# Reordering the shared step schedule: gather groups interleaved with the one-hot tables, gram split into halves, MLP split into three stages

A Trainium2 kernel in raw Bass, reviewed for correctness before it was run.

## The reference

~~~python
import numpy as np
import jax
import jax.numpy as jnp
def _softmax(x, axis=-1):
    return jax.nn.softmax(x, axis=axis)
def _gelu(x):
    return jax.nn.gelu(x, approximate=True)
def _silu(x):
    return jax.nn.silu(x)
def _sigmoid(x):
    return jax.nn.sigmoid(x)
def _layernorm(x, axis=-1, eps=1e-05):
    m = jnp.mean(x, axis=axis, keepdims=True)
    v = jnp.var(x, axis=axis, keepdims=True)
    return (x - m) / jnp.sqrt(v + eps)
def _scatter_add(tgt, idx, src, axis=0):
    return tgt.at[idx].add(src)
def _segment_sum(src, seg, n):
    return jax.ops.segment_sum(src, seg, n)
kernel_name = 'mk_dlrm_tower_d1_rec_r8_812003'
def setup_inputs(seed: int=0):
    np.random.seed(seed)
    _w = jnp.asarray
    def _rec_inputs():
        import jax
        import jax.numpy as jnp
        _tk = jax.random.key(seed)
        ids = jnp.stack([jax.random.randint(jax.random.fold_in(_tk, 200 + f), (512,), 0, v, jnp.int32) for f, v in enumerate([1000, 1000, 12500, 125000, 1000, 1250, 12500, 1000, 12500, 12500, 1250, 12500, 1000, 1250, 1250, 1000, 1000, 12500, 12500, 1250, 1250, 12500, 1250, 1000, 1000, 1250])], axis=1)
        tbl_0 = 0.05 * jax.random.normal(jax.random.fold_in(_tk, 500 + 0), (1000, 128), jnp.float32)
        tbl_1 = 0.05 * jax.random.normal(jax.random.fold_in(_tk, 500 + 1), (1000, 128), jnp.float32)
        tbl_2 = 0.05 * jax.random.normal(jax.random.fold_in(_tk, 500 + 2), (12500, 128), jnp.float32)
        tbl_3 = 0.05 * jax.random.normal(jax.random.fold_in(_tk, 500 + 3), (125000, 128), jnp.float32)
        tbl_4 = 0.05 * jax.random.normal(jax.random.fold_in(_tk, 500 + 4), (1000, 128), jnp.float32)
        tbl_5 = 0.05 * jax.random.normal(jax.random.fold_in(_tk, 500 + 5), (1250, 128), jnp.float32)
        tbl_6 = 0.05 * jax.random.normal(jax.random.fold_in(_tk, 500 + 6), (12500, 128), jnp.float32)
        tbl_7 = 0.05 * jax.random.normal(jax.random.fold_in(_tk, 500 + 7), (1000, 128), jnp.float32)
        tbl_8 = 0.05 * jax.random.normal(jax.random.fold_in(_tk, 500 + 8), (12500, 128), jnp.float32)
        tbl_9 = 0.05 * jax.random.normal(jax.random.fold_in(_tk, 500 + 9), (12500, 128), jnp.float32)
        tbl_10 = 0.05 * jax.random.normal(jax.random.fold_in(_tk, 500 + 10), (1250, 128), jnp.float32)
        tbl_11 = 0.05 * jax.random.normal(jax.random.fold_in(_tk, 500 + 11), (12500, 128), jnp.float32)
        tbl_12 = 0.05 * jax.random.normal(jax.random.fold_in(_tk, 500 + 12), (1000, 128), jnp.float32)
        tbl_13 = 0.05 * jax.random.normal(jax.random.fold_in(_tk, 500 + 13), (1250, 128), jnp.float32)
        tbl_14 = 0.05 * jax.random.normal(jax.random.fold_in(_tk, 500 + 14), (1250, 128), jnp.float32)
        tbl_15 = 0.05 * jax.random.normal(jax.random.fold_in(_tk, 500 + 15), (1000, 128), jnp.float32)
        tbl_16 = 0.05 * jax.random.normal(jax.random.fold_in(_tk, 500 + 16), (1000, 128), jnp.float32)
        tbl_17 = 0.05 * jax.random.normal(jax.random.fold_in(_tk, 500 + 17), (12500, 128), jnp.float32)
        tbl_18 = 0.05 * jax.random.normal(jax.random.fold_in(_tk, 500 + 18), (12500, 128), jnp.float32)
        tbl_19 = 0.05 * jax.random.normal(jax.random.fold_in(_tk, 500 + 19), (1250, 128), jnp.float32)
        tbl_20 = 0.05 * jax.random.normal(jax.random.fold_in(_tk, 500 + 20), (1250, 128), jnp.float32)
        tbl_21 = 0.05 * jax.random.normal(jax.random.fold_in(_tk, 500 + 21), (12500, 128), jnp.float32)
        tbl_22 = 0.05 * jax.random.normal(jax.random.fold_in(_tk, 500 + 22), (1250, 128), jnp.float32)
        tbl_23 = 0.05 * jax.random.normal(jax.random.fold_in(_tk, 500 + 23), (1000, 128), jnp.float32)
        tbl_24 = 0.05 * jax.random.normal(jax.random.fold_in(_tk, 500 + 24), (1000, 128), jnp.float32)
        tbl_25 = 0.05 * jax.random.normal(jax.random.fold_in(_tk, 500 + 25), (1250, 128), jnp.float32)
        _rk = jax.random.fold_in(_tk, 7)
        r_dense_features = 7.22013e-05 + 1.00017 * jax.random.normal(jax.random.fold_in(_rk, 101), (512, 128), jnp.float32)
        W_top1 = 0.0456912 * jax.random.normal(jax.random.fold_in(_tk, 801), (479, 512), jnp.float32)
        W_top2 = 0.0441942 * jax.random.normal(jax.random.fold_in(_tk, 802), (512, 256), jnp.float32)
        W_top3 = 0.0625 * jax.random.normal(jax.random.fold_in(_tk, 803), (256, 1), jnp.float32)
        b_top1 = jnp.zeros((512,), jnp.float32)
        b_top2 = jnp.zeros((256,), jnp.float32)
        return (r_dense_features, ids, tbl_0, tbl_1, tbl_2, tbl_3, tbl_4, tbl_5, tbl_6, tbl_7, tbl_8, tbl_9, tbl_10, tbl_11, tbl_12, tbl_13, tbl_14, tbl_15, tbl_16, tbl_17, tbl_18, tbl_19, tbl_20, tbl_21, tbl_22, tbl_23, tbl_24, tbl_25, W_top1, b_top1, W_top2, b_top2, W_top3)
    r_dense_features, ids, tbl_0, tbl_1, tbl_2, tbl_3, tbl_4, tbl_5, tbl_6, tbl_7, tbl_8, tbl_9, tbl_10, tbl_11, tbl_12, tbl_13, tbl_14, tbl_15, tbl_16, tbl_17, tbl_18, tbl_19, tbl_20, tbl_21, tbl_22, tbl_23, tbl_24, tbl_25, W_top1, b_top1, W_top2, b_top2, W_top3 = _rec_inputs()
    def _L0_rec_setup():
        import jax, jax.numpy as jnp
        import numpy as np
        FEATURE_NUM = 27
        key = jax.random.key(seed)
        k1, k2 = jax.random.split(key)
        B, N, D = (8192, FEATURE_NUM - 1, 128)
        dense_features = jax.random.normal(k1, (B, D), dtype=jnp.float32)
        sparse_features = jax.random.normal(k2, (B, N, D), dtype=jnp.float32)
        return {'dense_features': dense_features, 'sparse_features': sparse_features}
    _L0_rec_all = _L0_rec_setup()
    _L0_rec_in = {k: v for k, v in _L0_rec_all.items() if k in ()}
    del _L0_rec_all
    return {'r_dense_features': r_dense_features, 'ids': ids, 'tbl_0': tbl_0, 'tbl_1': tbl_1, 'tbl_2': tbl_2, 'tbl_3': tbl_3, 'tbl_4': tbl_4, 'tbl_5': tbl_5, 'tbl_6': tbl_6, 'tbl_7': tbl_7, 'tbl_8': tbl_8, 'tbl_9': tbl_9, 'tbl_10': tbl_10, 'tbl_11': tbl_11, 'tbl_12': tbl_12, 'tbl_13': tbl_13, 'tbl_14': tbl_14, 'tbl_15': tbl_15, 'tbl_16': tbl_16, 'tbl_17': tbl_17, 'tbl_18': tbl_18, 'tbl_19': tbl_19, 'tbl_20': tbl_20, 'tbl_21': tbl_21, 'tbl_22': tbl_22, 'tbl_23': tbl_23, 'tbl_24': tbl_24, 'tbl_25': tbl_25, 'W_top1': W_top1, 'b_top1': b_top1, 'W_top2': W_top2, 'b_top2': b_top2, 'W_top3': W_top3}
def reference(r_dense_features, ids, tbl_0, tbl_1, tbl_2, tbl_3, tbl_4, tbl_5, tbl_6, tbl_7, tbl_8, tbl_9, tbl_10, tbl_11, tbl_12, tbl_13, tbl_14, tbl_15, tbl_16, tbl_17, tbl_18, tbl_19, tbl_20, tbl_21, tbl_22, tbl_23, tbl_24, tbl_25, W_top1, b_top1, W_top2, b_top2, W_top3):
    import jax
    import jax.numpy as jnp
    def _L0_rec_ref(dense_features, sparse_features):
        import jax, jax.numpy as jnp
        import numpy as np
        FEATURE_NUM = 27
        combined = jnp.concatenate([dense_features[:, None, :], sparse_features], axis=1)
        interactions = jnp.einsum('bfd,bgd->bfg', combined, combined)
        iu, ju = jnp.triu_indices(FEATURE_NUM, k=1)
        return interactions[:, iu, ju]
    e = jnp.stack([tbl_0[ids[:, 0]], tbl_1[ids[:, 1]], tbl_2[ids[:, 2]], tbl_3[ids[:, 3]], tbl_4[ids[:, 4]], tbl_5[ids[:, 5]], tbl_6[ids[:, 6]], tbl_7[ids[:, 7]], tbl_8[ids[:, 8]], tbl_9[ids[:, 9]], tbl_10[ids[:, 10]], tbl_11[ids[:, 11]], tbl_12[ids[:, 12]], tbl_13[ids[:, 13]], tbl_14[ids[:, 14]], tbl_15[ids[:, 15]], tbl_16[ids[:, 16]], tbl_17[ids[:, 17]], tbl_18[ids[:, 18]], tbl_19[ids[:, 19]], tbl_20[ids[:, 20]], tbl_21[ids[:, 21]], tbl_22[ids[:, 22]], tbl_23[ids[:, 23]], tbl_24[ids[:, 24]], tbl_25[ids[:, 25]]], axis=1)
    z = _L0_rec_ref(r_dense_features, e)
    z = z.reshape(z.shape[0], -1)
    h = jnp.concatenate([z, r_dense_features], axis=1)
    h = jnp.maximum(h @ W_top1 + b_top1, 0.0)
    h = jnp.maximum(h @ W_top2 + b_top2, 0.0)
    y = h @ W_top3
    return y
_drawn_inputs = setup_inputs
def setup_inputs(seed=0):
    import zlib
    import numpy as np
    out = dict(_drawn_inputs(seed))
    spreads = {'b_top1': (0.0, 0.1), 'b_top2': (0.0, 0.1)}
    factors = {}
    for name, (base, spread) in spreads.items():
        noise = np.random.default_rng([zlib.crc32(name.encode()), seed]).standard_normal(out[name].shape)
        drawn = base * np.exp(spread * noise) if base else spread * noise
        out[name] = jnp.asarray(drawn.astype(out[name].dtype))
    for name, factor in factors.items():
        out[name] = (out[name] * factor).astype(out[name].dtype)
    return out
~~~

## The kernel before

This version passed the check below.

~~~python
import concourse.bass as bass
from concourse import mybir
from contextlib import ExitStack
P = 128
D = 128
TILES = 4
NF = 27
SLOTS = (NF - 1) // 2
NPAIR = NF * SLOTS
ZC = 3
ZP = NPAIR // ZC
H1, H2 = 512, 256
N1, N2 = H1 // P, H2 // P
QUADS = 4
QG = P // QUADS
HALVES = 2
GH = QG // HALVES
TR = 125
ROWS = [1000, 1000, 12500, 125000, 1000, 1250, 12500, 1000, 12500, 12500, 1250, 12500, 1000, 1250,
        1250, 1000, 1000, 12500, 12500, 1250, 1250, 12500, 1250, 1000, 1000, 1250]
N_ONEHOT = 9
ONEHOT = sorted(range(len(ROWS)), key=lambda f: ROWS[f])[:N_ONEHOT]
GATHERED = [f for f in range(len(ROWS)) if f not in ONEHOT]
ORDER = [0] + [1 + f for f in ONEHOT + GATHERED]
GRP = 4
GROUPS = [GATHERED[i:i + GRP] for i in range(0, len(GATHERED), GRP)]
KMAX = max(ROWS[f] for f in ONEHOT) // TR
KH = KMAX // 2
TB = 3
RING = 2
OHB = 4
C_ID = 0
C_ROW = C_ID + P
C_NEG = C_ROW + 18
C_FAR = C_NEG + 18
C_LAST = C_FAR + SLOTS
C_END = C_LAST + SLOTS
def row_at(k, row, base):
    at = base + (0 if k == 8 else 8) + row
    return slice(at, at + 1)
def partner(k, i):
    if i == k:
        return NF - 1
    return k if k < i <= k + SLOTS else k + SLOTS
def build(nc, dense, ids, ids_rows, tables, consts, w1z, w1d, b1, w2, b2, w3, z_dram, out):
    f32, f32r, i32 = mybir.dt.float32, mybir.dt.float32r, mybir.dt.int32
    ALU, ACT = mybir.AluOpType, mybir.ActivationFunctionType
    steps, early = [("dense",)], N_ONEHOT - len(GROUPS)
    for j in range(N_ONEHOT):
        steps.append(("onehot", j))
        if j >= early:
            steps.append(("group", 0, j - early))
    steps.append(("gram", 0))
    for t in range(1, TILES):
        steps += [("group", t, g) for g in range(len(GROUPS))] + [("gram", t), ("mlp", t - 1)]
    steps.append(("mlp", TILES - 1))
    moves = [s for s in steps if s[0] in ("dense", "onehot", "group")]
    by_dve = [n for n, s in enumerate(moves) if s[0] == "group" and s[2] % 2 == 0]
    with ExitStack() as ctx:
        def sb(name, shape, dt=f32):
            return ctx.enter_context(nc.sbuf_tensor(name, shape, dt))
        def sem(name):
            return ctx.enter_context(nc.semaphore(name))
        ids_sb = sb("ids_sb", [P, TILES, len(ROWS)], i32)
        const_sb = sb("const_sb", [P, C_END])
        dense_sb = sb("dense_sb", [P, TILES, D])
        dense_t = sb("dense_t", [D, TILES, P])
        emb = sb("emb", [P, TILES, len(GATHERED), D])
        cols = sb("cols", [D, TILES, P, NF])
        ids_row = sb("ids_row", [P, TB, TILES * P], i32)
        table = sb("table", [TR, TB, KMAX, D])
        table_hi = sb("table_hi", [TR, 2, KMAX, D], f32r)
        table_lo = sb("table_lo", [TR, 2, KMAX, D], f32r)
        onehot = sb("onehot", [TR, OHB, KH, TILES * P], f32r)
        distance = sb("distance", [TR, 2, TILES * P])
        z = sb("z", [P, 2, SLOTS, QG])
        zt = sb("zt", [P, 2, ZC, P])
        w1z_sb = sb("w1z_sb", [P, ZC, H1])
        w1d_sb = sb("w1d_sb", [D, H1])
        w2_sb = sb("w2_sb", [P, N1, H2])
        b2_sb = sb("b2_sb", [P, N2])
        w3_sb = sb("w3_sb", [P, N2])
        h1 = sb("h1", [P, N1, P])
        h2 = sb("h2", [P, N2, P])
        y_sb = sb("y_sb", [P, TILES])
        def bank(name):
            return ctx.enter_context(nc.psum_tensor(name, [P, 512], f32))
        ring = [bank(f"ring{i}") for i in range(RING)]
        gram = [bank(f"gram{i}") for i in range(HALVES)]
        h1_ps = [bank(f"h1_ps{i}") for i in range(2)]
        h2_ps = [bank(f"h2_ps{i}") for i in range(N2)]
        ident = const_sb[:, C_ID:C_ID + P]
        s_ids, s_const, s_dense, s_w1, s_w2 = map(sem, ("s_ids", "s_const", "s_dense", "s_w1", "s_w2"))
        s_gather = [[sem(f"s_gather{t}_{g}") for g in range(len(GROUPS))] for t in range(TILES)]
        s_table = [sem(f"s_table{i}") for i in range(TB)]
        s_idrow = [sem(f"s_idrow{i}") for i in range(TB)]
        s_hi, s_lo, s_oh = sem("s_hi"), sem("s_lo"), sem("s_oh")
        s_dist, s_oha = sem("s_dist"), sem("s_oha")
        s_ohused = sem("s_ohused")
        s_full = sem("s_full")
        s_act, s_dve = sem("s_act"), sem("s_dve")
        s_clear = sem("s_clear")
        s_ones = sem("s_ones")
        s_gram = sem("s_gram")
        s_near, s_far, s_z = sem("s_near"), sem("s_far"), sem("s_z")
        s_store = [sem(f"s_store{i}") for i in range(2)]
        s_zt = [sem(f"s_zt{i}") for i in range(2)]
        s_h1m, s_h1 = sem("s_h1m"), sem("s_h1")
        s_h1d = sem("s_h1d")
        s_h2m, s_h2, s_h2d = sem("s_h2m"), sem("s_h2"), sem("s_h2d")
        s_ym, s_y, s_out = sem("s_ym"), sem("s_y"), sem("s_out")
        def empties(n):
            if n in by_dve:
                return s_dve, by_dve.index(n) + 1
            return s_act, n + 1 - len([m for m in by_dve if m < n])
        def filled(n):
            if moves[n][0] == "onehot":
                return s_ohused, 2 * (moves[n][1] + 1)
            return s_full, len([m for m in moves[:n + 1] if m[0] != "onehot"])
        def ktiles(j):
            return ROWS[ONEHOT[j]] // TR
        def column_out(n):
            s = moves[n]
            if s[0] == "group":
                at = 1 + N_ONEHOT + GRP * s[2]
                return cols[:, s[1], :, at:at + len(GROUPS[s[2]])].rearrange("d p f -> d f p")
            return cols[:, :, :, 0 if s[0] == "dense" else 1 + s[1]]
        def column_in(n):
            s = moves[n]
            if s[0] == "group":
                k = len(GROUPS[s[2]])
                return ring[n % RING][:, 0:k * P].rearrange("d (f p) -> d f p", p=P)
            return ring[n % RING][:, :].rearrange("d (t p) -> d t p", p=P)
        def z_rows(t):
            return z_dram[t].rearrange("(k i) (q g) -> q i k g", i=NF, q=QUADS)
        block = ctx.enter_context(nc.Block())
        @block.sync
        def _(sp):
            def load_table(j):
                k = ktiles(j)
                if j >= TB:
                    sp.wait_ge(s_lo, j - TB + 1)
                    sp.wait_ge(s_oh, 2 * (j - TB + 1))
                    sp.wait_ge(s_oha, 2 * (j - TB + 1))
                sp.dma_start(ids_row[:, j % TB, :],
                             ids_rows[ONEHOT[j]:ONEHOT[j] + 1, :].to_broadcast([P, TILES * P])
                             ).then_inc(s_idrow[j % TB], 16)
                rows = tables[ONEHOT[j]].rearrange("(p k) d -> p k d", k=k)
                for a, b in ((0, TR // 16 * 16), (TR // 16 * 16, TR)):
                    sp.dma_start(table[a:b, j % TB, 0:k, :], rows[a:b]).then_inc(s_table[j % TB], 16)
            for j in range(N_ONEHOT // 2):
                load_table(j)
            sp.dma_start(w1z_sb[0:ZP, :, :], w1z).then_inc(s_w1, 16)
            sp.dma_start(w1z_sb[ZP:ZP + 1, 0, :], b1).then_inc(s_w1, 16)
            sp.dma_start(w1d_sb[:], w1d).then_inc(s_w1, 16)
            sp.dma_start(w2_sb[:], w2.rearrange("(k p) n -> p k n", p=P)).then_inc(s_w2, 16)
            sp.dma_start(b2_sb[:], b2).then_inc(s_w2, 16)
            sp.dma_start(w3_sb[:], w3).then_inc(s_w2, 16)
            for j in range(N_ONEHOT // 2, N_ONEHOT):
                load_table(j)
            sp.wait_ge(s_ones, 1)
            for t in range(TILES):
                sp.wait_ge(s_z, HALVES * (t + 1))
                for q in (range(QUADS) if t < TILES - 1 else range(QUADS // 2)):
                    sp.dma_start(z_rows(t)[q], z[32 * q:32 * q + NF, t % 2]).then_inc(s_store[t % 2], 16)
                sp.wait_ge(s_store[t % 2], 16 * QUADS * (t // 2 + 1))
                if t >= 2:
                    sp.wait_ge(s_h1m, 2 * (t - 1))
                sp.dma_start(zt[0:ZP, t % 2], z_dram[t].rearrange("(c p) b -> p c b", p=ZP)
                             ).then_inc(s_zt[t % 2], 16)
            sp.wait_ge(s_y, TILES)
            sp.dma_start(out.rearrange("(p t) o -> p (t o)", t=TILES), y_sb[:]).then_inc(s_out, 16)
            sp.wait_ge(s_out, 16)
        @block.gpsimd
        def _(pool):
            pool.wait_ge(s_ids, 16)
            for t in range(TILES):
                for n, f in enumerate(GATHERED):
                    nc.gpsimd.indirect_dma_start(
                        emb[:, t, n, :], None, tables[f],
                        bass.IndirectOffsetOnAxis(ap=ids_sb[:, t, f:f + 1], axis=0),
                    ).then_inc(s_gather[t][n // GRP], 16)
        @block.tensor
        def _(pe):
            n = 0
            def claim():
                if n >= RING:
                    pe.wait_ge(*empties(n - RING))
            pe.wait_ge(s_const, 16)
            for s in steps:
                if s[0] == "dense":
                    pe.wait_ge(s_dense, 16)
                    for t in range(TILES):
                        last = nc.tensor.transpose(ring[0][:, t * P:(t + 1) * P], dense_sb[:, t, :], ident)
                    last.then_inc(s_full, 1)
                    n += 1
                elif s[0] == "onehot":
                    j, k = s[1], ktiles(s[1])
                    claim()
                    pe.wait_ge(s_hi, j + 1)
                    pe.wait_ge(s_lo, j + 1)
                    for half in range(2):
                        pe.wait_ge(s_oh, 2 * j + half + 1)
                        for c in range(k // 2):
                            if c == k // 2 - 1:
                                pe.wait_ge(s_oha, 2 * j + half + 1)
                            row = half * (k // 2) + c
                            for part in (table_hi, table_lo):
                                last = nc.tensor.matmul(
                                    ring[n % RING][:, :], part[:, j % 2, row, :],
                                    onehot[:, (2 * j + half) % OHB, c, :],
                                    start=(row == 0 and part is table_hi),
                                    stop=(row == k - 1 and part is table_lo))
                        if half == 0:
                            last.then_inc(s_ohused, 1)
                    last.then_inc(s_ohused, 1)
                    n += 1
                elif s[0] == "group":
                    _, t, g = s
                    claim()
                    pe.wait_ge(s_gather[t][g], 16 * len(GROUPS[g]))
                    for i in range(len(GROUPS[g])):
                        last = nc.tensor.transpose(ring[n % RING][:, i * P:(i + 1) * P],
                                                   emb[:, t, GRP * g + i, :], ident)
                    last.then_inc(s_full, 1)
                    n += 1
                elif s[0] == "gram":
                    t = s[1]
                    at = max(m for m in range(len(moves)) if moves[m][:2] == ("group", t))
                    for engine in (True, False):
                        pe.wait_ge(*empties(max(m for m in range(at + 1) if (m in by_dve) == engine)))
                    if t == 0:
                        pe.wait_ge(s_clear, 1)
                    for half in range(HALVES):
                        if t:
                            pe.wait_ge(s_z, HALVES * (t - 1) + half + 1)
                        for g in range(GH):
                            for q in range(QUADS):
                                x = cols[:, t, QG * q + GH * half + g, :]
                                last = nc.tensor.matmul(
                                    gram[half][32 * q:32 * q + NF, NF * g:NF * (g + 1)], x, x,
                                    start=True, stop=True, tile_position=(0, 32 * q))
                        last.then_inc(s_gram, 1)
                else:
                    t = s[1]
                    if t == 0:
                        pe.wait_ge(s_w1, 48)
                        pe.wait_ge(s_w2, 48)
                    if t:
                        pe.wait_ge(s_h1, t)
                        pe.wait_ge(s_h1d, t)
                    for m in range(N1):
                        o = h1_ps[m // 2][:, (m % 2) * P:(m % 2 + 1) * P]
                        nc.tensor.matmul(o, w1d_sb[:, m * P:(m + 1) * P], dense_t[:, t, :],
                                         start=(m % 2 == 0), stop=False, skip_group_check=True)
                    pe.wait_ge(s_zt[t % 2], 16 * (t // 2 + 1))
                    for m in range(N1):
                        o = h1_ps[m // 2][:, (m % 2) * P:(m % 2 + 1) * P]
                        for c in range(ZC):
                            k = ZP + 1 if c == 0 else ZP
                            last = nc.tensor.matmul(o, w1z_sb[0:k, c, m * P:(m + 1) * P],
                                                    zt[0:k, t % 2, c, :], start=False,
                                                    stop=(c == ZC - 1), skip_group_check=True)
                        if m % 2:
                            last.then_inc(s_h1m, 1)
                    for m in range(N2):
                        if m == 0 and t:
                            pe.wait_ge(s_h2, t)
                            pe.wait_ge(s_h2d, t)
                            pe.wait_ge(s_y, t)
                        for c in range(N1):
                            if m == 0 and c == 0:
                                pe.wait_ge(s_h1, t + 1)
                            if m == 0 and c == 2:
                                pe.wait_ge(s_h1d, t + 1)
                            last = nc.tensor.matmul(h2_ps[m][:, 0:P], w2_sb[:, c, m * P:(m + 1) * P],
                                                    h1[:, c, :], start=(c == 0), stop=(c == N1 - 1))
                        last.then_inc(s_h2m, 1)
                    for m in range(N2):
                        pe.wait_ge(*((s_h2, t + 1) if m == 0 else (s_h2d, t + 1)))
                        last = nc.tensor.matmul(h2_ps[0][:, P:P + 1], h2[:, m, :], w3_sb[:, m:m + 1],
                                                start=(m == 0), stop=(m == N2 - 1))
                    last.then_inc(s_ym, 1)
        @block.scalar
        def _(act):
            act.dma_start(ids_sb[:], ids).then_inc(s_ids, 16)
            act.dma_start(const_sb[:], consts).then_inc(s_const, 16)
            act.dma_start(dense_sb[:], dense.rearrange("(p t) d -> p t d", t=TILES)).then_inc(s_dense, 16)
            def share(j):
                k = ktiles(j)
                act.wait_ge(s_idrow[j % TB], 16 * (j // TB + 1))
                if j:
                    act.wait_ge(s_oha, 2 * j)
                for half in range(2):
                    row = (half + 1) * (k // 2) - 1
                    nc.scalar.activation(distance[:, half, :], ids_row[0:TR, j % TB, :], ACT.Abs,
                                         bias=const_sb[0:TR, row_at(k, row, C_NEG)]).then_inc(s_dist, 1)
                for half in range(2):
                    h = 2 * j + half
                    if h >= OHB:
                        act.wait_ge(s_ohused, h - OHB + 1)
                    act.wait_ge(s_dist, h + 1)
                    nc.scalar.activation(onehot[:, h % OHB, k // 2 - 1, :], distance[:, half, :], ACT.Relu,
                                         bias=1.0, scale=-1.0).then_inc(s_oha, 1)
            def part_hi(j):
                act.wait_ge(s_table[j % TB], 32 * (j // TB + 1))
                if j >= 2:
                    act.wait_ge(s_ohused, 2 * (j - 1))
                nc.scalar.activation(table_hi[:, j % 2, 0:ktiles(j), :], table[:, j % TB, 0:ktiles(j), :],
                                     ACT.Copy).then_inc(s_hi, 1)
            part_hi(0)
            act.wait_ge(s_const, 16)
            share(0)
            n = 0
            for s in steps:
                if s in moves:
                    if s[0] == "dense":
                        act.wait_ge(s_full, n + 1)
                        nc.scalar.activation(dense_t[:], column_in(n), ACT.Copy)
                    if s[0] == "onehot" and s[1] + 1 < N_ONEHOT:
                        part_hi(s[1] + 1)
                        share(s[1] + 1)
                    if n not in by_dve:
                        act.wait_ge(*filled(n))
                        nc.scalar.activation(column_out(n), column_in(n), ACT.Copy).then_inc(s_act, 1)
                    n += 1
                elif s == ("gram", TILES - 1):
                    act.wait_ge(s_z, HALVES * TILES)
                    for q in range(QUADS // 2, QUADS):
                        act.dma_start(z_rows(s[1])[q], z[32 * q:32 * q + NF, s[1] % 2]).then_inc(s_store[s[1] % 2], 16)
                elif s[0] == "mlp":
                    t = s[1]
                    act.wait_ge(s_h1m, 2 * t + 1)
                    if t:
                        act.wait_ge(s_h2m, N2 * t)
                    nc.scalar.activation(h1[:, 0:2, :], h1_ps[0][:, 0:2 * P].rearrange("p (m b) -> p m b", b=P),
                                         ACT.Relu).then_inc(s_h1, 1)
                    act.wait_ge(s_h2m, N2 * t + 1)
                    if t:
                        act.wait_ge(s_ym, t)
                    nc.scalar.activation(h2[:, 0, :], h2_ps[0][:, 0:P], ACT.Relu,
                                         bias=b2_sb[:, 0:1]).then_inc(s_h2, 1)
        @block.vector
        def _(dve):
            for half in range(HALVES):
                last = nc.vector.memset(gram[half][:, :], 0.0)
            last.then_inc(s_clear, 1)
            nc.vector.memset(zt[96:P, :, :, :], 1.0).then_inc(s_ones, 1)
            dve.wait_ge(s_const, 16)
            def prepare(j):
                k = ktiles(j)
                dve.wait_ge(s_table[j % TB], 32 * (j // TB + 1))
                dve.wait_ge(s_hi, j + 1)
                if j >= 2:
                    dve.wait_ge(s_ohused, 2 * (j - 1))
                nc.vector.tensor_tensor(table_lo[:, j % 2, 0:k, :], table[:, j % TB, 0:k, :],
                                        table_hi[:, j % 2, 0:k, :].bitcast(f32),
                                        ALU.subtract).then_inc(s_lo, 1)
                dve.wait_ge(s_idrow[j % TB], 16 * (j // TB + 1))
                for half in range(2):
                    h = 2 * j + half
                    if h >= OHB:
                        dve.wait_ge(s_ohused, h - OHB + 1)
                    for c in range(k // 2 - 1):
                        row = half * (k // 2) + c
                        last = nc.vector.tensor_scalar(
                            onehot[:, h % OHB, c, :], ids_row[0:TR, j % TB, :],
                            const_sb[0:TR, row_at(k, row, C_ROW)], None, ALU.is_equal)
                    last.then_inc(s_oh, 1)
            prepare(0)
            n = 0
            for s in steps:
                if s[0] == "onehot" and s[1] + 1 < N_ONEHOT:
                    prepare(s[1] + 1)
                if s in moves:
                    if n in by_dve:
                        dve.wait_ge(*filled(n))
                        nc.vector.tensor_copy(column_out(n), column_in(n)).then_inc(s_dve, 1)
                    n += 1
                elif s[0] == "gram":
                    t = s[1]
                    if t >= 2:
                        dve.wait_ge(s_store[t % 2], 16 * QUADS * (t // 2))
                    for half in range(HALVES):
                        dve.wait_ge(s_gram, HALVES * t + half + 1)
                        g = gram[half][:, 0:GH * NF].rearrange("p (g j) -> p j g", j=NF)
                        o = z[:, t % 2, :, GH * half:GH * (half + 1)]
                        nc.vector.tensor_copy(o, g[:, 0:SLOTS, :]).then_inc(s_near, 1)
                        dve.wait_ge(s_near, HALVES * t + half + 1)
                        nc.vector.copy_predicated(
                            o, const_sb[:, C_FAR:C_FAR + SLOTS].bitcast(i32).unsqueeze(2).to_broadcast([P, SLOTS, GH]),
                            g[:, SLOTS:2 * SLOTS, :]).then_inc(s_far, 1)
                        dve.wait_ge(s_far, HALVES * t + half + 1)
                        nc.vector.copy_predicated(
                            o, const_sb[:, C_LAST:C_LAST + SLOTS].bitcast(i32).unsqueeze(2).to_broadcast([P, SLOTS, GH]),
                            g[:, NF - 1:NF, :].to_broadcast([P, SLOTS, GH])).then_inc(s_z, 1)
                elif s[0] == "mlp":
                    t = s[1]
                    dve.wait_ge(s_h1m, 2 * t + 2)
                    if t:
                        dve.wait_ge(s_h2m, N2 * t)
                    nc.vector.tensor_scalar(h1[:, 2:4, :], h1_ps[1][:, 0:2 * P].rearrange("p (m b) -> p m b", b=P),
                                            0.0, None, ALU.max).then_inc(s_h1d, 1)
                    dve.wait_ge(s_h2m, N2 * t + 2)
                    if t:
                        dve.wait_ge(s_ym, t)
                    nc.vector.tensor_scalar(h2[:, 1, :], h2_ps[1][:, 0:P], b2_sb[:, 1:2], 0.0,
                                            ALU.add, ALU.max).then_inc(s_h2d, 1)
                    dve.wait_ge(s_ym, t + 1)
                    nc.vector.tensor_copy(y_sb[:, t:t + 1], h2_ps[0][:, P:P + 1]).then_inc(s_y, 1)
def kernel(**inputs):
    import numpy as np
    import concourse.bacc as bacc
    from concourse.bass_utils import run_bass_kernel_spmd
    nc = bacc.Bacc("TRN2", target_bir_lowering=False, num_devices=1)
    arrays = {}
    def given(name, a):
        arrays[name] = a = np.ascontiguousarray(a)
        return nc.dram_tensor(name, a.shape, mybir.dt.from_np(a.dtype), kind="ExternalInput").ap()
    ids = np.asarray(inputs["ids"]).reshape(P, TILES, len(ROWS))
    w1 = np.asarray(inputs["W_top1"])
    iu, ju = np.triu_indices(NF, k=1)
    row_of = {(int(a), int(b)): r for r, (a, b) in enumerate(zip(iu, ju))}
    pair_rows = []
    consts = np.zeros((P, C_END), np.float32)
    consts[:, C_ID:C_ID + P] = np.eye(P)
    rows = np.concatenate([np.arange(P * k).reshape(P, k) for k in (8, 10)], axis=1)
    consts[:, C_ROW:C_ROW + 18] = rows
    consts[:, C_NEG:C_NEG + 18] = -rows
    for k in range(SLOTS):
        for i in range(NF):
            j = partner(k, i)
            a, b = sorted((ORDER[i], ORDER[j]))
            pair_rows.append(row_of[a, b])
            at = {k: None, k + SLOTS: C_FAR, NF - 1: C_LAST}[j] if i != k else C_LAST
            if at is not None:
                consts[i::32, at + k] = 1.0
    args = [
        given("dense", inputs["r_dense_features"]),
        given("ids", ids),
        given("ids_rows", ids.transpose(2, 1, 0).reshape(len(ROWS), TILES * P)),
        [given(f"tbl_{f}", inputs[f"tbl_{f}"]) for f in range(len(ROWS))],
        given("consts", consts),
        given("w1z", w1[pair_rows].reshape(ZC, ZP, H1).transpose(1, 0, 2)),
        given("w1d", w1[NPAIR:]),
        given("b1", np.asarray(inputs["b_top1"]).reshape(1, H1)),
        given("w2", inputs["W_top2"]),
        given("b2", np.asarray(inputs["b_top2"]).reshape(N2, P).T),
        given("w3", np.asarray(inputs["W_top3"]).reshape(N2, P).T),
        nc.dram_tensor("z_dram", (TILES, NPAIR, P), mybir.dt.float32, kind="Internal").ap(),
        nc.dram_tensor("y", (TILES * P, 1), mybir.dt.float32, kind="ExternalOutput").ap(),
    ]
    build(nc, *args)
    r = run_bass_kernel_spmd(nc, [arrays], core_ids=[0])
    return r.results[0]["y"]
~~~

## The change

The change rebuilds the static `steps` list that the tensor, scalar and vector engines all walk. Gathered groups are placed between the one-hot tables at the rate at which the gathers are expected to land (`GATHERS_PER_TABLE, GATHERS_AHEAD = 3.3, 4`), so groups of tile 1 are already transposed while the last tables are being looked up. Each gram becomes two steps, one per half, and each MLP becomes `mlp1`, `mlp2` and `mlp3`. Transposes or another tile's work can then fill the time an engine would spend waiting on its peers.

~~~diff
--- before.py
+++ after.py
@@ -27,8 +27,9 @@
 KMAX = max(ROWS[f] for f in ONEHOT) // TR
 KH = KMAX // 2
 TB = 3
 RING = 2
+GATHERS_PER_TABLE, GATHERS_AHEAD = 3.3, 4
 OHB = 4
 C_ID = 0
 C_ROW = C_ID + P
 C_NEG = C_ROW + 18
@@ -44,17 +45,40 @@
     return k if k < i <= k + SLOTS else k + SLOTS
 def build(nc, dense, ids, ids_rows, tables, consts, w1z, w1d, b1, w2, b2, w3, z_dram, out):
     f32, f32r, i32 = mybir.dt.float32, mybir.dt.float32r, mybir.dt.int32
     ALU, ACT = mybir.AluOpType, mybir.ActivationFunctionType
-    steps, early = [("dense",)], N_ONEHOT - len(GROUPS)
+    groups = [("group", t, g) for t in range(TILES) for g in range(len(GROUPS))]
+    steps = [("dense",)]
     for j in range(N_ONEHOT):
         steps.append(("onehot", j))
-        if j >= early:
-            steps.append(("group", 0, j - early))
-    steps.append(("gram", 0))
-    for t in range(1, TILES):
-        steps += [("group", t, g) for g in range(len(GROUPS))] + [("gram", t), ("mlp", t - 1)]
-    steps.append(("mlp", TILES - 1))
+        while (groups[0][1] * len(GATHERED) + (groups[0][2] + 1) * GRP
+               <= GATHERS_AHEAD + GATHERS_PER_TABLE * (j + 1)):
+            steps.append(groups.pop(0))
+    def take(t, n):
+        while n and groups and groups[0][1] <= t:
+            steps.append(groups.pop(0))
+            n -= 1
+    take(0, GRP)
+    steps.append(("gram", 0, 0))
+    take(1, 1)
+    steps.append(("gram", 0, 1))
+    take(1, NF)
+    steps.append(("gram", 1, 0))
+    take(2, 1)
+    steps.append(("gram", 1, 1))
+    take(2, 1)
+    steps.append(("mlp1", 0))
+    take(2, 1)
+    steps.append(("mlp2", 0))
+    take(2, 1)
+    steps += [("mlp1", 1), ("mlp3", 0)]
+    take(2, NF)
+    steps += [("mlp2", 1), ("gram", 2, 0), ("mlp3", 1)]
+    take(3, 1)
+    steps.append(("gram", 2, 1))
+    take(3, NF)
+    steps += [("gram", 3, 0), ("gram", 3, 1), ("mlp1", 2), ("mlp2", 2), ("mlp3", 2)]
+    steps += [("mlp1", 3), ("mlp2", 3), ("mlp3", 3)]
     moves = [s for s in steps if s[0] in ("dense", "onehot", "group")]
     by_dve = [n for n, s in enumerate(moves) if s[0] == "group" and s[2] % 2 == 0]
     with ExitStack() as ctx:
         def sb(name, shape, dt=f32):
@@ -224,25 +248,25 @@
                                                    emb[:, t, GRP * g + i, :], ident)
                     last.then_inc(s_full, 1)
                     n += 1
                 elif s[0] == "gram":
-                    t = s[1]
-                    at = max(m for m in range(len(moves)) if moves[m][:2] == ("group", t))
-                    for engine in (True, False):
-                        pe.wait_ge(*empties(max(m for m in range(at + 1) if (m in by_dve) == engine)))
+                    _, t, half = s
+                    if half == 0:
+                        at = moves.index(("group", t, len(GROUPS) - 1))
+                        for engine in (True, False):
+                            pe.wait_ge(*empties(max(m for m in range(at + 1) if (m in by_dve) == engine)))
                     if t == 0:
                         pe.wait_ge(s_clear, 1)
-                    for half in range(HALVES):
-                        if t:
-                            pe.wait_ge(s_z, HALVES * (t - 1) + half + 1)
-                        for g in range(GH):
-                            for q in range(QUADS):
-                                x = cols[:, t, QG * q + GH * half + g, :]
-                                last = nc.tensor.matmul(
-                                    gram[half][32 * q:32 * q + NF, NF * g:NF * (g + 1)], x, x,
-                                    start=True, stop=True, tile_position=(0, 32 * q))
-                        last.then_inc(s_gram, 1)
-                else:
+                    else:
+                        pe.wait_ge(s_z, HALVES * (t - 1) + half + 1)
+                    for g in range(GH):
+                        for q in range(QUADS):
+                            x = cols[:, t, QG * q + GH * half + g, :]
+                            last = nc.tensor.matmul(
+                                gram[half][32 * q:32 * q + NF, NF * g:NF * (g + 1)], x, x,
+                                start=True, stop=True, tile_position=(0, 32 * q))
+                    last.then_inc(s_gram, 1)
+                elif s[0] == "mlp1":
                     t = s[1]
                     if t == 0:
                         pe.wait_ge(s_w1, 48)
                         pe.wait_ge(s_w2, 48)
@@ -262,8 +286,10 @@
                                                     zt[0:k, t % 2, c, :], start=False,
                                                     stop=(c == ZC - 1), skip_group_check=True)
                         if m % 2:
                             last.then_inc(s_h1m, 1)
+                elif s[0] == "mlp2":
+                    t = s[1]
                     for m in range(N2):
                         if m == 0 and t:
                             pe.wait_ge(s_h2, t)
                             pe.wait_ge(s_h2d, t)
@@ -275,8 +301,10 @@
                                 pe.wait_ge(s_h1d, t + 1)
                             last = nc.tensor.matmul(h2_ps[m][:, 0:P], w2_sb[:, c, m * P:(m + 1) * P],
                                                     h1[:, c, :], start=(c == 0), stop=(c == N1 - 1))
                         last.then_inc(s_h2m, 1)
+                else:
+                    t = s[1]
                     for m in range(N2):
                         pe.wait_ge(*((s_h2, t + 1) if m == 0 else (s_h2d, t + 1)))
                         last = nc.tensor.matmul(h2_ps[0][:, P:P + 1], h2[:, m, :], w3_sb[:, m:m + 1],
                                                 start=(m == 0), stop=(m == N2 - 1))
@@ -323,19 +351,21 @@
                     if n not in by_dve:
                         act.wait_ge(*filled(n))
                         nc.scalar.activation(column_out(n), column_in(n), ACT.Copy).then_inc(s_act, 1)
                     n += 1
-                elif s == ("gram", TILES - 1):
+                elif s == ("gram", TILES - 1, HALVES - 1):
                     act.wait_ge(s_z, HALVES * TILES)
                     for q in range(QUADS // 2, QUADS):
                         act.dma_start(z_rows(s[1])[q], z[32 * q:32 * q + NF, s[1] % 2]).then_inc(s_store[s[1] % 2], 16)
-                elif s[0] == "mlp":
+                elif s[0] == "mlp1":
                     t = s[1]
                     act.wait_ge(s_h1m, 2 * t + 1)
                     if t:
                         act.wait_ge(s_h2m, N2 * t)
                     nc.scalar.activation(h1[:, 0:2, :], h1_ps[0][:, 0:2 * P].rearrange("p (m b) -> p m b", b=P),
                                          ACT.Relu).then_inc(s_h1, 1)
+                elif s[0] == "mlp2":
+                    t = s[1]
                     act.wait_ge(s_h2m, N2 * t + 1)
                     if t:
                         act.wait_ge(s_ym, t)
                     nc.scalar.activation(h2[:, 0, :], h2_ps[0][:, 0:P], ACT.Relu,
@@ -377,36 +407,38 @@
                         dve.wait_ge(*filled(n))
                         nc.vector.tensor_copy(column_out(n), column_in(n)).then_inc(s_dve, 1)
                     n += 1
                 elif s[0] == "gram":
-                    t = s[1]
+                    _, t, half = s
                     if t >= 2:
                         dve.wait_ge(s_store[t % 2], 16 * QUADS * (t // 2))
-                    for half in range(HALVES):
-                        dve.wait_ge(s_gram, HALVES * t + half + 1)
-                        g = gram[half][:, 0:GH * NF].rearrange("p (g j) -> p j g", j=NF)
-                        o = z[:, t % 2, :, GH * half:GH * (half + 1)]
-                        nc.vector.tensor_copy(o, g[:, 0:SLOTS, :]).then_inc(s_near, 1)
-                        dve.wait_ge(s_near, HALVES * t + half + 1)
-                        nc.vector.copy_predicated(
-                            o, const_sb[:, C_FAR:C_FAR + SLOTS].bitcast(i32).unsqueeze(2).to_broadcast([P, SLOTS, GH]),
-                            g[:, SLOTS:2 * SLOTS, :]).then_inc(s_far, 1)
-                        dve.wait_ge(s_far, HALVES * t + half + 1)
-                        nc.vector.copy_predicated(
-                            o, const_sb[:, C_LAST:C_LAST + SLOTS].bitcast(i32).unsqueeze(2).to_broadcast([P, SLOTS, GH]),
-                            g[:, NF - 1:NF, :].to_broadcast([P, SLOTS, GH])).then_inc(s_z, 1)
-                elif s[0] == "mlp":
+                    dve.wait_ge(s_gram, HALVES * t + half + 1)
+                    g = gram[half][:, 0:GH * NF].rearrange("p (g j) -> p j g", j=NF)
+                    o = z[:, t % 2, :, GH * half:GH * (half + 1)]
+                    far, last = (const_sb[:, c:c + SLOTS].bitcast(i32).unsqueeze(2).to_broadcast([P, SLOTS, GH])
+                                 for c in (C_FAR, C_LAST))
+                    nc.vector.tensor_copy(o, g[:, 0:SLOTS, :]).then_inc(s_near, 1)
+                    dve.wait_ge(s_near, HALVES * t + half + 1)
+                    nc.vector.copy_predicated(o, far, g[:, SLOTS:2 * SLOTS, :]).then_inc(s_far, 1)
+                    dve.wait_ge(s_far, HALVES * t + half + 1)
+                    nc.vector.copy_predicated(o, last, g[:, NF - 1:NF, :].to_broadcast([P, SLOTS, GH])
+                                              ).then_inc(s_z, 1)
+                elif s[0] == "mlp1":
                     t = s[1]
                     dve.wait_ge(s_h1m, 2 * t + 2)
                     if t:
                         dve.wait_ge(s_h2m, N2 * t)
                     nc.vector.tensor_scalar(h1[:, 2:4, :], h1_ps[1][:, 0:2 * P].rearrange("p (m b) -> p m b", b=P),
                                             0.0, None, ALU.max).then_inc(s_h1d, 1)
+                elif s[0] == "mlp2":
+                    t = s[1]
                     dve.wait_ge(s_h2m, N2 * t + 2)
                     if t:
                         dve.wait_ge(s_ym, t)
                     nc.vector.tensor_scalar(h2[:, 1, :], h2_ps[1][:, 0:P], b2_sb[:, 1:2], 0.0,
                                             ALU.add, ALU.max).then_inc(s_h2d, 1)
+                elif s[0] == "mlp3":
+                    t = s[1]
                     dve.wait_ge(s_ym, t + 1)
                     nc.vector.tensor_copy(y_sb[:, t:t + 1], h2_ps[0][:, P:P + 1]).then_inc(s_y, 1)
 def kernel(**inputs):
     import numpy as np
~~~

## The check

The check is the build for the chip, then a run in the instruction-level simulator with its race detector on. The run must end, and the outputs must be finite and agree with the reference within bounds. The ways it can end:

A. it passes
B. a data race: two accesses to the same memory (SBUF, PSUM or DRAM) that nothing orders, a PSUM bank conflict among them
C. a semaphore race: a wait that different increments can meet, or an increment or clear that is not ordered with a wait and can change what the wait sees
D. deadlock or hang: instructions wait on each other for ever, whether the build finds the cycle, the simulator stops, or the run times out
E. NaN or inf turns up in an output or on the way
F. wrong values: finite, but they differ from the reference by more than the check allows
G. a read of memory that was never written or still holds another tile's data, or an access out of bounds
H. the build refuses the kernel: no space, an operand or instruction that the hardware rules do not allow, or a check of the builder such as low-precision accumulation
I. the chip stops the program with an error

## The review, before the run

The arithmetic per step is unchanged. The risk is whether each wait still covers what it covered in the old order, so the schedule is expanded first.

**Schedule.** `len(GATHERED)` is 17, with five groups per tile. The limit `4 + 3.3*(j+1)` runs 7.3, 10.6, 13.9, 17.2, 20.5, 23.8, 27.1, 30.4, 33.7. One group follows each table: (0,0) to (0,4) after tables 0 to 4, and (1,0) to (1,3) after tables 5 to 8. Moves are therefore dense=0, table j=2j+1, and the group after it=2j+2. Group (0,4) is move 10, table 8 is move 17 and group (1,3) is move 18. Then come `gram(0,0)`, group (1,4)=19, `gram(0,1)`, `gram(1,0)`, and so on.

**cols: least trust.** ScalarE writes `cols[:, :, :, 1 + j]` for each table, and TensorE reads all 27 columns in gram.
- The guard is `at = moves.index(("group", t, len(GROUPS) - 1))`, followed by `empties` of the last move of each engine up to `at`.
- In the old order group (0,4) came after table 8, so this covered every table. Now `at` is 10 for t=0.
- The DVE wait is `s_dve >= 3`. The last ScalarE move up to 10 is move 9 (table 4), so the other wait is `s_act >= 8`. Tables 5 to 8 lie outside it.
- Ring claims cover part of the gap. Move 17 claims move 15 (table 7), which gives `s_act >= 12`. Move 18 claims move 16, a DVE move, which says nothing about ScalarE.
- The copy of table 8 is ScalarE's 13th increment. The first TensorE wait for 13 is the claim of move 19, after `gram(0,0)`.

Other paths from that copy to `gram(0,0)` were sought. `s_clear` is an early memset. `s_gather[1][3]` comes from the Pool queue. The DVE copy of move 16 does not wait for ScalarE's copy of move 17. Program order on TensorE covers only the table 8 matmuls into the ring, not the evacuation into `cols`. The Trainium skill's "Trainium Architecture — The Big Picture" says engines run in parallel and synchronise only through semaphores. ScalarE's write of column 9 and the `x = cols[:, t, ...]` read therefore have no order.

The four transposes of group (1,3) and their gather wait may delay the gram past the copy, so values may come out right. That is timing, not ordering. `gram(0,1)` is safe through move 19's claim. For t≥1, `at` lies beyond move 17.

**Checked and found safe.**
- Ring: `claim`, `filled` and `empties` derive from the same `moves`, so counts match the new order.
- Gram banks: `gram(t, half)` waits for `s_z >= 2(t-1)+half+1`, the last read of that bank, or for `s_clear` at t=0.
- z buffers: `gram(2,*)` and `gram(3,*)` on DVE wait for 64 on `s_store[t % 2]`, which is four stores.
- zt: the reload waits for `s_h1m >= 2(t-1)`, after `mlp1` of t-2.
- h1: ScalarE and DVE `mlp1` wait for `s_h2m >= 2t`, so running `mlp1 1` before `mlp3 0` does not overwrite live data. h1_ps reuse waits for `s_h1` and `s_h1d`.
- h2 and h2_ps: `mlp2 1` comes after `mlp3 0` and waits for `s_h2`, `s_h2d` and `s_y`. Writers of h2 wait for `s_ym`.
- Deadlock: all three engines follow one list. `mlp1 0` needs `s_zt` from SP, which needs `s_z >= 2`, produced earlier in DVE's order. `mlp2 1` needs `s_y >= 1` from DVE `mlp3 0`, also earlier. Pool waits only for `s_ids`. No cycle found.
- Semaphores: each gather group waits for its full total on its own semaphore. The shared `s_store[1]` at t=3 is unchanged.
- Shapes, operands, memory and numerics are unchanged. The `far, last` views are the former expressions.

If the gram did run early it would read never-written bytes of column 9. The unordered pair is the more direct report.

Chances: A 7%, B 84%, C 1%, D 2%, E 2%, F 1%, G 2%, H 1%, I 0%.
Forecast: B.

## The result

The version read memory that it had not written, or went out of bounds.

~~~text
RuntimeError: Attempt to read data for sbuf tensor cols (id: 11) accessed memory that's partially uninitialized
~~~

## The repair

A later version passed the same check. Against the failing version:

~~~diff
--- before.py
+++ after.py
@@ -251,7 +251,8 @@
                 elif s[0] == "gram":
                     _, t, half = s
                     if half == 0:
-                        at = moves.index(("group", t, len(GROUPS) - 1))
+                        at = max(moves.index(("onehot", N_ONEHOT - 1)),
+                                 moves.index(("group", t, len(GROUPS) - 1)))
                         for engine in (True, False):
                             pe.wait_ge(*empties(max(m for m in range(at + 1) if (m in by_dve) == engine)))
                     if t == 0:
~~~

## Why

**The fault.** The gram reads all 27 columns of a tile: `x = cols[:, t, QG * q + GH * half + g, :]`. Columns 1 to 9 come from the one-hot tables, whose copies `cols[:, :, :, 0 if s[0] == "dense" else 1 + s[1]]` run on ScalarE. The gram's only explicit wait for those copies is built from one anchor:

`at = moves.index(("group", t, len(GROUPS) - 1))`

The gram then waits, for each engine, until that engine's last move up to `at` is done. This covers the tables only if the tile's last group comes after the last table. For tile 0 that held in the earlier order: with `early` = 4, group (0,4) was move 14 and table 8 was move 13.

**The new order breaks it.** In the loop with `GATHERS_AHEAD + GATHERS_PER_TABLE * (j + 1)`, group (0,4) needs 20. The limit reaches 20.5 at j = 4, so group (0,4) is move 10. Tables 5 to 8 are moves 11, 13, 15 and 17, and group (1,3) is move 18, just before `gram(0,0)`.

With `at` = 10 the waits are:
- `s_dve >= 3`, for move 10;
- `s_act >= 8`, for move 9, which is table 4.

The ring claims add some cover. Move 17 claims the slot of move 15, so TensorE has already seen `s_act >= 12`, which covers tables 5 to 7. Move 18 claims the slot of move 16, a VectorE move. The copy of table 8 is ScalarE's 13th increment. TensorE first waits for 13 in the claim of move 19, which comes after `gram(0,0)`.

**How the message arises.** TensorE finishes the table 8 matmuls, transposes group (1,3) and starts `gram(0,0)`. ScalarE is released by those same table 8 matmuls and copies 512 elements per partition into column 9. If TensorE gets there first, 26 columns of tile 0 are written and column 9 is not. No line writes column 9 of `cols` earlier, so those bytes have never been written. That is the reported "partially uninitialized" read of `cols`. The message names no column or instruction. The counts leave column 9 in `gram(0,0)` as the only uncovered place.

**The repair.** The anchor becomes the maximum of `moves.index(("onehot", N_ONEHOT - 1))` and the old index. For t = 0 that is max(17, 10) = 17. The waits become `s_dve >= 5` (move 16) and `s_act >= 13` (move 17), and 13 is the copy of table 8. This is a cure: it orders the writer before the reader and does not merely fill the memory. For t = 1 the last group is move 19, and later tiles lie further on, so nothing changes there. No cycle is added: the wait in front of ScalarE's copy is on `s_ohused`, whose increments come from matmuls earlier in TensorE's order, and ScalarE's step before it is already covered by the claim of move 17.

**What has nothing to do with it.** The rewritten `moves.index(...)` picks the same move as the old `max(...)` expression; the schedule moved under it. The `half == 0` guard is harmless, since half 1 follows half 0 on TensorE and also follows the claim of move 19. The split of the MLP into `mlp1`, `mlp2` and `mlp3` and the rewritten VectorE gram code are left unchanged by the repair, and the repaired version passed.

**Not settled.** How far TensorE ran ahead is not shown. Nor is it shown whether the race detector would also have reported the pair had the read come later.

## On a chip

Yes, it could do harm, though no chip run is shown: nothing in the code orders the column 9 write before the gram, and the Trainium skill's "Trainium Architecture — The Big Picture" says engines synchronise only through semaphores and that unsynchronised access is a real hazard. If TensorE ran ahead, it would multiply whatever bytes SBUF held there, and nothing in the kernel would stop it; if ScalarE won, the result would be right.

## The review in hindsight

The review named the cause exactly: `at` = 10, a wait of `s_act >= 8`, 12 from the ring claims, and 13 needed for table 8. It chose B where the result is G.

The step that went wrong is "The unordered pair is the more direct report". It assumed, without working out the delay, that the race detector would speak first.

The code offered two pointers the other way, the first of which the review itself noted. The copy of table 8 is the first and only write of column 9, with no memset and no earlier tenant of `cols`, so a read that overtakes it necessarily meets never-written bytes. Between the table 8 matmuls and the gram, TensorE has only four transposes if the gather has landed and VectorE's copy of move 16 is done, while ScalarE starts its 512-element copy only when those matmuls end. An early read was therefore a live outcome, and the review gave G only 2%.

The trace of schedule, claims and counts was right and located the fault before any run.

## What to carry to other kernels

When a static schedule shared by several engines is reordered, recompute every wait whose target is derived from a position in it: "the last group of this tile" stood for "everything the gram reads" only while the tables came before it. List what the consumer reads, find the semaphore value of each producer's last write, and compare it with the value waited for. If the unordered write is the first write to that memory, allow for an uninitialised-read report as well as a race report.
